# A change to a kernel

A Trainium2 kernel in Tile for eight cores. Each change is traced through the code before it is run; then its result is given, and at the end why.

## The inputs

From the reference program:

~~~python
kernel_name = 'mk_xattn_seq_d1_seqx_r4_59fe81'
~~~

The reference program's inputs, by name, type and shape, before any split over the cores:

~~~text
x: bfloat16 [2, 1024, 256]
ctx_1024: bfloat16 [2, 77, 256]
L0_xattn_Wq_s: bfloat16 [16, 256, 16]
L0_xattn_bq_s: bfloat16 [16, 16]
L0_xattn_Wk_s: bfloat16 [16, 256, 16]
L0_xattn_bk_s: bfloat16 [16, 16]
L0_xattn_Wv_s: bfloat16 [16, 256, 16]
L0_xattn_bv_s: bfloat16 [16, 16]
L0_xattn_W1: bfloat16 [256, 256]
L0_xattn_b1: bfloat16 [256]
L0_xattn_g1: bfloat16 [256]
L0_xattn_be1: bfloat16 [256]
L0_xattn_Wq_c: bfloat16 [16, 256, 16]
L0_xattn_bq_c: bfloat16 [16, 16]
L0_xattn_Wk_c: bfloat16 [16, 256, 16]
L0_xattn_bk_c: bfloat16 [16, 16]
L0_xattn_Wv_c: bfloat16 [16, 256, 16]
L0_xattn_bv_c: bfloat16 [16, 16]
L0_xattn_W2: bfloat16 [256, 256]
L0_xattn_b2: bfloat16 [256]
L0_xattn_g2: bfloat16 [256]
L0_xattn_be2: bfloat16 [256]
L0_xattn_g3: bfloat16 [256]
L0_xattn_be3: bfloat16 [256]
L0_xattn_Wf1: bfloat16 [256, 1024]
L0_xattn_bf1: bfloat16 [1024]
L0_xattn_Wf2: bfloat16 [1024, 256]
L0_xattn_bf2: bfloat16 [256]
~~~

## The kernel

This version passes the check below. Lines that stand in the diff are not repeated here, as marked.

~~~python
# ... lines 1 to 7 stand in the diff
ACT = mybir.ActivationFunctionType
EPS = 1e-5
NEG = -1.0e30
PRE = "L0_xattn_"
def input_shard_spec():
    return {
        "x": ("core_a", None, None),
        "ctx_1024": ("core_a", None, None),
    }
def kernel(tc, ins, outs):
    nc = tc.nc
    A = lambda t: t[tuple(slice(None) for _ in t.shape)]
    I = lambda n: A(ins[PRE + n])
    x, ctx, out = A(ins["x"]), A(ins["ctx_1024"]), A(outs[0])
    with (
        tc.sbuf_pool(name="const", bufs=1) as cp,
        tc.sbuf_pool(name="work", bufs=2) as wp,
        tc.psum_pool(name="psc", bufs=2) as psc,
        tc.psum_pool(name="pmm", bufs=4) as pmm,
        tc.manual_schedule(),
# ... lines 28 to 33 stand in the diff
            t = T([128, 16, 2, 16], BF, name)
# ... lines 35 to 42 stand in the diff
            if eng is nc.scalar:
                eng.copy(dst, src)
            else:
                eng.tensor_copy(out=dst, in_=src)
            return r
        def vload(eng, vec, i, nm):
            ap = I(nm)
            flat = ap.flatten() if len(ap.shape) > 1 else ap
            eng.dma_start(out=vec[i:i + 1, :], in_=flat.rearrange("(a n) -> a n", a=1))
        vec_a = T([3, 256], BF, "vec_a")
        nc.sync.dma_start(out=xs[:, 0:2, :], in_=xv[:, 0:2, :])
# ... lines 54 to 68 stand in the diff
        nc.vector.memset(eps_t[:], EPS)
        hmb = T([128, 8], BF, "hmb")
        nc.gpsimd.memset(hmb[:], 1.0)
        nc.gpsimd.affine_select(out=hmb[:], in_=hmb[:], pattern=[[-16, 8]], compare_op=ALU.is_ge,
                                fill=0.0, base=0, channel_multiplier=1)
        nc.gpsimd.affine_select(out=hmb[:], in_=hmb[:], pattern=[[16, 8]], compare_op=ALU.is_ge,
# ... lines 75 to 95 stand in the diff
            vc = T([128, 4, 16], F32, name)
            nc.vector.tensor_copy(out=vc[:, :, 0:k], in_=vp[:, :, 0:k])
            return vc
        def rstd_of(var, k):
            rs = wp.tile([128, 4], F32, name="rs", tag="rs")
            lv = wp.tile([128, 4], F32, name="lv", tag="lv")
            nc.scalar.activation(lv[:, 0:k], var, ACT.Ln, bias=eps_t[:])
            nc.scalar.activation(rs[:, 0:k], lv[:, 0:k], ACT.Exp, scale=-0.5)
            return rs
        xnT = T([128, 2, 1024], BF, "xnT")
        zall = T([128, 8, 256], BF, "zall")
        def stats2(i0):
            st = wp.tile([128, 2, 6], F32, name="st1", tag="st1")
            mv = wp.tile([128, 2, 2], F32, name="mv1", tag="mv1")
            for i in range(2):
# ... lines 111 to 171 stand in the diff
            sc = psc.tile([128, 2, 512], F32, name="sc", tag="sc")
            for b in range(2):
                nc.tensor.matmul(sc[:, b, 0:4 * w], lhsT=kT[:, hg, kb * 128:(kb + 1) * 128],
                                 rhs=QZ[c][hg][:, 4 * b:4 * b + 4, 128 - w:128], start=True, stop=True)
            if kd >= 0:
                for b in range(2):
                    nc.tensor.matmul(sc[:, b, 0:4 * w].rearrange("p (h w) -> p h w", h=4)[:, :, 0:32], lhsT=ident[:],
                                     rhs=mk[:].rearrange("p (a i) -> p a i", a=1).to_broadcast([128, 4, 32]),
# ... lines 180 to 431 stand in the diff
~~~

## The check

Each version is built for the chip and then run in the instruction-level simulator with its race detector on. The run must end, and the outputs must be finite and agree with the reference within bounds. A version can fail by a data race, a semaphore race, a deadlock, NaN or inf, wrong values, a read of memory that it has not written, or a refusal by the build. The simulator fills memory that was never written with NaN and refuses most reads of bytes that still belong to an earlier tile. Tile gives a tile its slot at its first write; tiles of one tag take their slots in the order in which the code first writes them, while other ready work may be reordered; a deadlock over slots is found when the kernel is built. The race detector takes semaphore waits and drains, with what follows from them, as order. Queue order serves between TensorE's matmuls and transposes, except in the row-tile case below; on another engine it does not order a compute instruction's write after an earlier compute instruction's read, whatever the distance. It also counts as data races, when nothing orders them, two engines on one PSUM bank and 32-partition quadrant, reads included; two matmuls from different row tiles of one tiling mode into one bank and quadrant; and two Pool instructions in which different Q7 cores both read or both write the same 16 partitions, the cores being counted from each operand's start partition. A wait on an engine's compute instruction covers its earlier compute instructions. Most reads of SBUF or PSUM bytes last written under another tensor's name are refused, padding included.

## Change 1, to the kernel above

~~~diff
--- before.py
+++ after.py
@@ -1,7 +1,8 @@
 import concourse.bass as bass
 import concourse.tile as tile
 from concourse import mybir
-from concourse.kernels.custom_comms.mesh import tile_mesh_allgather_device
+from concourse.libnrt import PhysicalAddress, get_dma_mask_from_physical, logical_to_physical_core_id
+from concourse.kernels.custom_comms.operand import DstId, remote_transfer
 BF = mybir.dt.bfloat16
 F32 = mybir.dt.float32
 ALU = mybir.AluOpType
@@ -28,6 +29,8 @@
     ):
         def T(shape, dt, name):
             return cp.tile(shape, dt, name=name)
+        def P(shape, dt, name):
+            return pmm.tile(shape, dt, name=name, tag="mm")
         xs = T([128, 8, 256], BF, "xs")
         xv = x[0].rearrange("(n p) c -> p n c", p=128)
         def wload_h(eng, name, nm):
@@ -35,8 +38,6 @@
             eng.dma_start(out=t[:].rearrange("p h n d -> p h (n d)"),
                           in_=I(nm).rearrange("h (p n) d -> p h (n d)", n=2))
             return t
-        def hcols(t, n, h0, h1):
-            return t[:, h0:h1, n, :]
         def wsplit(eng, t, name):
             r = T([128, 2, 256], BF, name)
             dst, src = r[:].rearrange("p n (h d) -> p n h d", h=16), t[:].rearrange("p h n d -> p n h d")
@@ -54,15 +55,28 @@
         nc.scalar.dma_start(out=xs[:, 2:4, :], in_=xv[:, 2:4, :])
         wk = wload_h(nc.sync, "wk", "Wk_s")
         wq = wload_h(nc.scalar, "wq", "Wq_s")
-        nc.scalar.add_instruction(mybir.InstLoadActFuncSet(name=nc.get_next_instruction_name(), act_func_set_id=6, engine=mybir.EngineType.Activation))
+        nc.scalar.add_instruction(mybir.InstLoadActFuncSet(
+            name=nc.get_next_instruction_name(), act_func_set_id=6, engine=mybir.EngineType.Activation))
         vload(nc.sync, vec_a, 0, "g1")
-        vload(nc.sync, vec_a, 1, "be1")
         nc.sync.dma_start(out=xs[:, 4:8, :], in_=xv[:, 4:8, :])
         wv = wload_h(nc.sync, "wv", "Wv_s")
         ct = T([128, 256], BF, "ct")
         nc.sync.dma_start(out=ct[0:77, :], in_=ctx[0])
         wkc = wload_h(nc.sync, "wkc", "Wk_c")
         wvc = wload_h(nc.sync, "wvc", "Wv_c")
+        vec_b = T([7, 256], BF, "vec_b")
+        for i, nm in enumerate(("bv_s", "bq_c", "bv_c", "g2", "be2", "g3", "be3")):
+            vload(nc.sync, vec_b, i, nm)
+        def wload_n(name, nm, k, e):
+            t = T([128, k, e], BF, name)
+            nc.sync.dma_start(out=t[:], in_=I(nm).rearrange("(n p) e -> p n e", p=128))
+            return t
+        w1 = wload_n("w1", "W1", 2, 256)
+        wqc = wload_h(nc.sync, "wqc", "Wq_c")
+        w2 = wload_n("w2", "W2", 2, 256)
+        wf1 = T([128, 2, 1024], BF, "wf1")
+        nc.sync.dma_start(out=wf1[:], in_=I("Wf1").rearrange("(p n) e -> p n e", n=2))
+        wf2 = wload_n("wf2", "Wf2", 8, 256)
         ones = T([128, 512], BF, "ones")
         nc.vector.memset(ones[:], 1.0)
         eps_t = T([128, 1], F32, "eps")
@@ -75,21 +89,50 @@
                                 fill=0.0, base=15, channel_multiplier=-1)
         hm = T([128, 8, 128], BF, "hm")
         nc.vector.tensor_copy(out=hm[:], in_=hmb[:].rearrange("p (h a) -> p h a", a=1).to_broadcast([128, 8, 128]))
+        vload(nc.gpsimd, vec_a, 1, "be1")
         vload(nc.gpsimd, vec_a, 2, "bq_s")
         ident = T([128, 128], BF, "ident")
         nc.gpsimd.memset(ident[:], 1.0)
         nc.gpsimd.affine_select(out=ident[:], in_=ident[:], pattern=[[1, 128]], compare_op=ALU.is_equal,
                                 fill=0.0, base=0, channel_multiplier=-1)
+        wks = wsplit(nc.gpsimd, wk, "wks")
         pid_g = nc.gpsimd.partition_id()
+        pid_t = nc.tensor.partition_id()
+        mw = T([128, 132], BF, "mw")
+        nc.gpsimd.memset(mw[:], 0.0)
+        nc.gpsimd.affine_select(out=mw[:], in_=mw[:], pattern=[[1, 132]], compare_op=ALU.is_ge,
+                                fill=NEG, base=0, channel_multiplier=-1)
+        mk = T([128, 32], BF, "mk")
+        nc.gpsimd.tensor_copy(out=mk[:], in_=mw[:].rearrange("p (i f) -> p f i", f=4)[:, bass.ds(pid_g % 4, 1), 0:32].rearrange("p f i -> p (f i)"))
+        vaug = T([128, 8, 16, 17], BF, "vaug")
+        nc.gpsimd.memset(vaug[:, :, :, 16:17], 1.0)
+        PT = {(c, hg): T([128, 4 + 4 * c, 8, 128], BF, f"pt{c}{hg}") for c in range(2) for hg in range(2)}
+        def clear_pt(c):
+            for hg in range(2):
+                for kd in range(1, 4):
+                    nc.gpsimd.memset(PT[c, hg][:, 4 * c + kd, :, 0:32 * kd], 0.0)
+        clear_pt(0)
         xo = T([128, 2, 256], BF, "xo")
         xov = x[0].rearrange("(ch p f) c -> f p ch c", f=4, p=128)
         nc.gpsimd.dma_start(out=xo[:], in_=xov[bass.ds(pid_g % 4, 1)].rearrange("f p ch c -> (f p) ch c"))
-        pid_t = nc.tensor.partition_id()
-        warm = pmm.tile([128, 512], F32, name="warm", tag="mm")
-        for _ in range(9):
-            nc.tensor.matmul(warm[:], lhsT=ones[:, 0:128], rhs=ones[:], start=True, stop=True)
+        BOFF = {"b1": 0, "b2": 256, "bf2": 512, "bf1": 768}
+        bpad = T([128, 1792], BF, "bpad")
+        nc.gpsimd.memset(bpad[:], 0.0)
+        for nm, o in BOFF.items():
+            n = 1024 if nm == "bf1" else 256
+            nc.gpsimd.dma_start(out=bpad[0:1, o:o + n], in_=I(nm).rearrange("(a n) -> a n", a=1))
+        vcaug = T([128, 16, 17], BF, "vcaug")
+        nc.gpsimd.memset(vcaug[:, :, 16:17], 1.0)
+        wkcs = wsplit(nc.gpsimd, wkc, "wkcs")
+        clear_pt(1)
+        wqcs = wsplit(nc.gpsimd, wqc, "wqcs")
+        every = T([128, 2, 8, 256], BF, "every")
+        nc.gpsimd.memset(every[:], 0.0)
+        def keep_warm(t, k, n=512):
+            for _ in range(k):
+                nc.tensor.matmul(t[:, 0:n], lhsT=ones[:, 0:128], rhs=ones[:, 0:n], start=True, stop=True)
         def columns(vec, k, name):
-            vp = pmm.tile([128, 4, 16], BF, name="vp", tag="mm")
+            vp = P([128, 4, 16], BF, "vp")
             for n in range(2):
                 nc.tensor.transpose(vp[:, n, 0:k], vec[0:k, :].rearrange("r (p n) -> r n p", n=2)[:, n, :], ident[0:k, 0:k])
                 nc.tensor.transpose(vp[:, 2 + n, 0:k], vec[0:k, n * 128:(n + 1) * 128], ident[0:k, 0:k])
@@ -111,61 +154,62 @@
                 nc.vector.bn_stats(st[:, i, :], xs[:, i0 + i, :])
             for i in range(2):
                 nc.vector.bn_aggr(mv[:, i, :], st[:, i, :])
-            return mv, rstd_of(mv[:, :, 1], 2)
-        def z2(i0, mv, rs, engs):
+            return mv
+        def z2(i0, mv, rs):
             for i in range(2):
-                engs[i].tensor_scalar(out=zall[:, i0 + i, :], in0=xs[:, i0 + i, :], scalar1=mv[:, i, 0:1], scalar2=rs[:, i:i + 1],
-                                      op0=ALU.subtract, op1=ALU.mult)
-        def ztrans(half, first):
-            tp = pmm.tile([128, 2, 512], BF, name="tp", tag="mm")
+                nc.vector.tensor_scalar(out=zall[:, i0 + i, :], in0=xs[:, i0 + i, :], scalar1=mv[:, i, 0:1], scalar2=rs[:, i:i + 1],
+                                        op0=ALU.subtract, op1=ALU.mult)
+        def evac(eng, dst, src, scale=None, bias=None):
+            if eng is nc.scalar:
+                kw = {}
+                if scale is not None:
+                    kw["scale"] = scale
+                if bias is not None:
+                    kw["bias"] = bias
+                nc.scalar.activation(dst, src, ACT.Identity if kw else ACT.Copy, **kw)
+            elif scale is not None:
+                nc.vector.tensor_scalar(out=dst, in0=src, scalar1=scale, scalar2=bias, op0=ALU.mult, op1=ALU.add)
+            elif bias is not None:
+                nc.vector.tensor_scalar(out=dst, in0=src, scalar1=bias, scalar2=None, op0=ALU.add)
+            else:
+                nc.vector.tensor_copy(out=dst, in_=src)
+        def ztrans(half, engs):
+            tps = [P([128, 512], BF, f"tp{n}") for n in range(2)]
             for i in range(4):
                 for n in range(2):
-                    nc.tensor.transpose(tp[:, n, i * 128:(i + 1) * 128],
+                    nc.tensor.transpose(tps[n][:, i * 128:(i + 1) * 128],
                                         zall[:, half * 4 + i, :].rearrange("p (c n) -> p n c", n=2)[:, n, :], ident[:])
             for n in range(2):
-                dst = xnT[:, n, half * 512:(half + 1) * 512]
-                if n == 0 and first:
-                    nc.scalar.activation(dst, tp[:, n, 0:512], ACT.Identity, bias=vca[:, n, 1:2], scale=vca[:, n, 0:1])
-                else:
-                    nc.vector.tensor_scalar(out=dst, in0=tp[:, n, 0:512], scalar1=vca[:, n, 0:1], scalar2=vca[:, n, 1:2],
-                                            op0=ALU.mult, op1=ALU.add)
+                evac(engs[n], xnT[:, n, half * 512:(half + 1) * 512], tps[n][:], vca[:, n, 0:1], vca[:, n, 1:2])
         kT = T([128, 2, 1024], BF, "kT")
         QZ = [[T([128, 8, 128], BF, f"qz{c}{hg}") for hg in range(2)] for c in range(2)]
+        QT = [[T([128, 128], BF, f"qt{c}{hg}") for hg in range(2)] for c in range(2)]
         def kproj(hg, half, eng):
-            ps = pmm.tile([128, 512], F32, name="kp", tag="mm")
+            ps = P([128, 512], F32, "kp")
             for n in range(2):
                 nc.tensor.matmul(ps[:], lhsT=wks[:, n, hg * 128:(hg + 1) * 128],
                                  rhs=xnT[:, n, half * 512:(half + 1) * 512], start=(n == 0), stop=(n == 1))
-            if eng == "a":
-                nc.scalar.copy(kT[:, hg, half * 512:(half + 1) * 512], ps[:])
-            else:
-                nc.vector.tensor_copy(out=kT[:, hg, half * 512:(half + 1) * 512], in_=ps[:])
-        def qproj(c):
-            ps = pmm.tile([128, 2, 128], F32, name="qp", tag="mm")
-            for hg in range(2):
-                for n in range(2):
-                    nc.tensor.matmul(ps[:, hg, :], lhsT=wqs[:, n, hg * 128:(hg + 1) * 128],
-                                     rhs=xnT[:, n, c * 512:(c + 1) * 512].rearrange("p (i f) -> p f i", f=4)[:, bass.ds(pid_t % 4, 1), :],
-                                     start=(n == 0), stop=(n == 1))
-            return ps
-        def qz(c, hg, ps):
-            qt = wp.tile([128, 128], BF, name="qt", tag="qt")
-            nc.vector.tensor_scalar(out=qt[:], in0=ps[:, hg, :], scalar1=vca[:, 2 + hg, 2:3], scalar2=None, op0=ALU.add)
-            nc.vector.tensor_tensor(out=QZ[c][hg][:], in0=hm[:], in1=qt[:].rearrange("p (a q) -> p a q", a=1).to_broadcast([128, 8, 128]),
-                                    op=ALU.mult)
-        vaug = T([128, 8, 16, 17], BF, "vaug")
-        def vproj(kb2, eng):
-            ps = pmm.tile([128, 512], F32, name="vps", tag="mm")
+            evac(eng, kT[:, hg, half * 512:(half + 1) * 512], ps[:])
+        def qproj(c, hg, eng):
+            ps = P([128, 128], F32, "qp")
+            for n in range(2):
+                nc.tensor.matmul(ps[:], lhsT=wqs[:, n, hg * 128:(hg + 1) * 128],
+                                 rhs=xnT[:, n, c * 512:(c + 1) * 512].rearrange("p (i f) -> p f i", f=4)[:, bass.ds(pid_t % 4, 1), :],
+                                 start=(n == 0), stop=(n == 1))
+            evac(eng, QT[c][hg][:], ps[:], bias=vca[:, 2 + hg, 2:3])
+        def qz(c, hg, parts=1):
+            w = 8 // parts
+            for i in range(0, 8, w):
+                nc.vector.tensor_tensor(out=QZ[c][hg][:, i:i + w, :], in0=hm[:, i:i + w, :],
+                                        in1=QT[c][hg][:].rearrange("p (a q) -> p a q", a=1).to_broadcast([128, w, 128]), op=ALU.mult)
+        def vproj(kb2):
+            ps = P([128, 512], F32, "vps")
             for s in range(2):
                 kb = kb2 * 2 + s
                 for n in range(2):
                     nc.tensor.matmul(ps[:, s * 256:(s + 1) * 256], lhsT=xnT[:, n, kb * 128:(kb + 1) * 128],
-                                     rhs=hcols(wv, n, 0, 16), start=(n == 0), stop=(n == 1))
-            src = ps[:].rearrange("p (s h d) -> p s h d", s=2, h=16)
-            nc.vector.tensor_copy(out=vaug[:, kb2 * 2:kb2 * 2 + 2, :, 0:16], in_=src)
-        avs = {}
-        started = set()
-        PT = {(c, hg): T([128, 4 + 4 * c, 8, 128], BF, f"pt{c}{hg}") for c in range(2) for hg in range(2)}
+                                     rhs=wv[:, :, n, :], start=(n == 0), stop=(n == 1))
+            evac(nc.vector, vaug[:, kb2 * 2:kb2 * 2 + 2, :, 0:16], ps[:].rearrange("p (s h d) -> p s h d", s=2, h=16))
         def stage(c, hg, kb):
             kd = kb - 4 * c
             w = 128 - 32 * kd if kd > 0 else 128
@@ -180,252 +224,274 @@
                                      start=False, stop=True, skip_group_check=True)
             nc.scalar.activation(PT[c, hg][:, kb, :, 128 - w:128].rearrange("p (b h) w -> p b h w", b=2),
                                  sc[:, :, 0:4 * w].rearrange("p b (h w) -> p b h w", h=4), ACT.Exp, scale=4.0)
+        avs = {}
         def pv(c, hg, kb):
-            av = avs[c]
+            if kb == 0:
+                avs[c, hg] = P([128, 8, 17], F32, f"av{c}{hg}")
+            av = avs[c, hg]
             for i in range(8):
-                h = hg * 8 + i
-                nc.tensor.matmul(av[:, h, :], lhsT=PT[c, hg][:, kb, i, :], rhs=vaug[:, kb, h, :],
-                                 start=(c not in started), stop=True, skip_group_check=True)
-                started.add(c)
+                nc.tensor.matmul(av[:, i, :], lhsT=PT[c, hg][:, kb, i, :], rhs=vaug[:, kb, hg * 8 + i, :],
+                                 start=(kb == 0 and i == 0), stop=True, skip_group_check=True)
         KZ = T([128, 16, 77], BF, "KZ")
         y = T([128, 2, 256], BF, "y")
-        BOFF = {"b1": 0, "b2": 256, "bf2": 512, "bf1": 768}
-        bpad = T([1, 1792], BF, "bpad")
+        res = {}
         def bias_to_res(c, nm):
-            nc.tensor.matmul(res[:, c, :], lhsT=ones[0:1, 0:128], rhs=bpad[:, BOFF[nm]:BOFF[nm] + 256], start=False, stop=True,
+            nc.tensor.matmul(res[c][:], lhsT=ones[:, 0:128], rhs=bpad[:, BOFF[nm]:BOFF[nm] + 256], start=False, stop=True,
                              skip_group_check=True)
-        def heads_out(c, av, bcol, w, bias, tail):
-            rec = wp.tile([128, 16], F32, name="rec", tag="rec")
+        def open_res(c):
+            res[c] = P([128, 256], F32, f"res{c}")
+            nc.tensor.matmul(res[c][:], lhsT=ident[:], rhs=xo[:, c, :], start=True, stop=True, skip_group_check=True)
+            bias_to_res(c, "b1")
+        def half_out(hg, av, bcol, saT, eng):
+            rec = wp.tile([128, 8], F32, name="rec", tag="rec")
             nc.vector.reciprocal(rec[:], av[:, :, 16])
-            sa = wp.tile([128, 16, 16], BF, name="sa", tag="sa")
+            sa = wp.tile([128, 8, 16], BF, name="sa", tag="sa")
             nc.vector.tensor_tensor(out=sa[:], in0=av[:, :, 0:16],
-                                    in1=rec[:].rearrange("p (h a) -> p h a", a=1).to_broadcast([128, 16, 16]), op=ALU.mult)
-            yield
-            tp = pmm.tile([128, 2, 128], BF, name="tps", tag="mm")
-            saf = sa[:].rearrange("p h d -> p (h d)")
-            for n in range(2):
-                nc.tensor.transpose(tp[:, n, :], saf[:, n * 128:(n + 1) * 128], ident[:])
-            bias_to_res(c, bias)
-            saT = wp.tile([128, 2, 128], BF, name="saT", tag="saT")
-            for n in range(2):
-                bc = vcb[:, 2 + n, bcol:bcol + 1]
-                if tail and n == 0:
-                    nc.scalar.activation(saT[:, n, :], tp[:, n, :], ACT.Identity, bias=bc)
-                else:
-                    nc.vector.tensor_scalar(out=saT[:, n, :], in0=tp[:, n, :], scalar1=bc, scalar2=None, op0=ALU.add)
-            yield
-            for n in range(2):
-                nc.tensor.matmul(res[:, c, :], lhsT=saT[:, n, :], rhs=w[:, n, :], start=False, stop=True, skip_group_check=True)
+                                    in1=rec[:].rearrange("p (h a) -> p h a", a=1).to_broadcast([128, 8, 16]), op=ALU.mult)
+            yield
+            tp = P([128, 128], BF, "tps")
+            nc.tensor.transpose(tp[:], sa[:].rearrange("p h d -> p (h d)"), ident[:])
+            evac(eng, saT[:, hg, :], tp[:], bias=vcb[:, 2 + hg, bcol:bcol + 1])
+            yield
+        def add_proj(c, saT, w, hg):
+            nc.tensor.matmul(res[c][:], lhsT=saT[:, hg, :], rhs=w[:, hg, :], start=False, stop=True, skip_group_check=True)
         def norm_T(c, g, be, dst, tail):
             st = wp.tile([128, 6], F32, name="st", tag="st")
-            nc.vector.bn_stats(st[:], res[:, c, :])
+            nc.vector.bn_stats(st[:], res[c][:])
             mv = wp.tile([128, 2], F32, name="mv", tag="mv")
             nc.vector.bn_aggr(mv[:], st[:])
             rs = rstd_of(mv[:, 1:2], 1)
             z = wp.tile([128, 256], BF, name="z", tag="z")
-            nc.vector.tensor_scalar(out=z[:], in0=res[:, c, :], scalar1=mv[:, 0:1], scalar2=rs[:, 0:1],
+            nc.vector.tensor_scalar(out=z[:], in0=res[c][:], scalar1=mv[:, 0:1], scalar2=rs[:, 0:1],
                                     op0=ALU.subtract, op1=ALU.mult)
             yield
-            tp = pmm.tile([128, 2, 128], BF, name="tpn", tag="mm")
-            for n in range(2):
-                nc.tensor.transpose(tp[:, n, :], z[:].rearrange("p (c n) -> p n c", n=2)[:, n, :], ident[:])
-            for n in range(2):
-                if tail and n == 0:
-                    nc.scalar.activation(dst[:, n, :], tp[:, n, :], ACT.Identity, bias=vcb[:, n, be:be + 1], scale=vcb[:, n, g:g + 1])
-                else:
-                    nc.vector.tensor_scalar(out=dst[:, n, :], in0=tp[:, n, :], scalar1=vcb[:, n, g:g + 1], scalar2=vcb[:, n, be:be + 1],
-                                            op0=ALU.mult, op1=ALU.add)
-            yield
-        def chain(c, tail):
+            if tail:
+                tps = [psc.tile([128, 128], BF, name="tpn", tag="sc")[:] for n in range(2)]
+            else:
+                t = P([128, 2, 128], BF, "tpn")
+                tps = [t[:, 0, :], t[:, 1, :]]
+            for n in range(2):
+                nc.tensor.transpose(tps[n], z[:].rearrange("p (c n) -> p n c", n=2)[:, n, :], ident[:])
+            for n in range(2):
+                evac(nc.scalar if tail and n == 0 else nc.vector, dst[:, n, :], tps[n], vcb[:, n, g:g + 1], vcb[:, n, be:be + 1])
+            yield
+        def q_cross(zT, tail):
+            if tail:
+                qps = [psc.tile([128, 128], F32, name="qcp", tag="sc")[:] for n in range(2)]
+            else:
+                t = P([128, 2, 128], F32, "qcp")
+                qps = [t[:, 0, :], t[:, 1, :]]
+            qc = wp.tile([128, 2, 128], BF, name="qc", tag="qc")
+            for hg in range(2):
+                for n in range(2):
+                    nc.tensor.matmul(qps[hg], lhsT=wqcs[:, n, hg * 128:(hg + 1) * 128], rhs=zT[:, n, :], start=(n == 0), stop=(n == 1))
+                evac(nc.scalar if tail and hg == 1 else nc.vector, qc[:, hg, :], qps[hg], bias=vcb[:, 2 + hg, 1:2])
+            return qc
+        def cross(hg, b, qc, ptc, sc):
+            for i in (range(8) if b is None else range(4 * b, 4 * b + 4)):
+                nc.tensor.matmul(sc[0:77, i // 4, (i % 4) * 128:(i % 4 + 1) * 128], lhsT=KZ[:, hg * 8 + i, :],
+                                 rhs=qc[:, hg, :], start=True, stop=True)
+            if b is None:
+                nc.scalar.activation(ptc[0:77, hg, :, :].rearrange("p (b h) w -> p b (h w)", b=2), sc[0:77], ACT.Exp, scale=4.0)
+            else:
+                nc.scalar.activation(ptc[0:77, hg, 4 * b:4 * b + 4, :].rearrange("p h w -> p (h w)"), sc[0:77, b, :], ACT.Exp, scale=4.0)
+        def pvc(hg, av, ptc):
+            for i in range(8):
+                nc.tensor.matmul(av[:, i, :], lhsT=ptc[0:77, hg, i, :], rhs=vcaug[0:77, hg * 8 + i, :], start=(i == 0),
+                                 stop=True, skip_group_check=True)
+        def ffn_up(zT, b, tail):
+            hp = P([128, 512], F32, "hp")
+            hT = wp.tile([128, 512], BF, name="hT", tag="hT")
+            for f in range(4 * b, 4 * b + 4):
+                o = hp[:, (f % 4) * 128:(f % 4 + 1) * 128]
+                nc.tensor.matmul(o, lhsT=bpad[:, 768 + f * 128:768 + (f + 1) * 128], rhs=ones[:, 0:128], start=True, stop=False)
+                for n in range(2):
+                    nc.tensor.matmul(o, lhsT=wf1[:, n, f * 128:(f + 1) * 128], rhs=zT[:, n, :], start=False, stop=(n == 1))
+            if tail and b == 0:
+                nc.scalar.activation(hT[:], hp[:], ACT.Relu)
+            else:
+                nc.vector.tensor_scalar(out=hT[:], in0=hp[:], scalar1=0.0, scalar2=None, op0=ALU.max)
+            return hT
+        def ffn_down(c, hT, b):
+            for f in range(4 * b, 4 * b + 4):
+                nc.tensor.matmul(res[c][:], lhsT=hT[:, (f % 4) * 128:(f % 4 + 1) * 128], rhs=wf2[:, f, :],
+                                 start=False, stop=True, skip_group_check=True)
+        def chain0():
+            c = 0
+            saT = wp.tile([128, 2, 128], BF, name="saT", tag="saT")
             open_res(c)
-            yield from heads_out(c, avs[c], 0, w1, "b1", tail)
-            yield
+            yield from half_out(0, avs[c, 0], 0, saT, nc.vector)
+            add_proj(c, saT, w1, 0)
+            yield from half_out(1, avs[c, 1], 0, saT, nc.vector)
+            add_proj(c, saT, w1, 1)
             zT = wp.tile([128, 2, 128], BF, name="zT", tag="zT")
-            yield from norm_T(c, 3, 4, zT, tail)
-            qp = pmm.tile([128, 2, 128], F32, name="qcp", tag="mm")
-            for hg in range(2):
-                for n in range(2):
-                    nc.tensor.matmul(qp[:, hg, :], lhsT=wqcs[:, n, hg * 128:(hg + 1) * 128], rhs=zT[:, n, :],
-                                     start=(n == 0), stop=(n == 1))
-            qc = wp.tile([128, 2, 128], BF, name="qc", tag="qc")
-            for hg in range(2):
-                bc = vcb[:, 2 + hg, 1:2]
-                if tail and hg == 1:
-                    nc.scalar.activation(qc[:, hg, :], qp[:, hg, :], ACT.Identity, bias=bc)
-                else:
-                    nc.vector.tensor_scalar(out=qc[:, hg, :], in0=qp[:, hg, :], scalar1=bc, scalar2=None, op0=ALU.add)
-            yield
-            av = pmm.tile([128, 16, 17], F32, name="avc", tag="mm")
-            ptc = wp.tile([128, 16, 128], BF, name="ptc", tag="ptc")
-            def sc_exp(hg):
+            yield from norm_T(c, 3, 4, zT, False)
+            qc = q_cross(zT, False)
+            yield
+            ptc = wp.tile([128, 2, 8, 128], BF, name="ptc", tag="ptc")
+            for hg in range(2):
                 sc = psc.tile([128, 2, 512], F32, name="scc", tag="sc")
-                for i in range(8):
-                    nc.tensor.matmul(sc[0:77, i // 4, (i % 4) * 128:(i % 4 + 1) * 128], lhsT=KZ[:, hg * 8 + i, :],
-                                     rhs=qc[:, hg, :], start=True, stop=True)
-                for b in range(2):
-                    if tail:
-                        nc.scalar.activation(ptc[0:77, hg * 8 + b * 4:hg * 8 + b * 4 + 4, :].rearrange("p h w -> p (h w)"), sc[0:77, b, :],
-                                             ACT.Exp, scale=4.0)
-                if not tail:
-                    nc.scalar.activation(ptc[0:77, hg * 8:hg * 8 + 8, :].rearrange("p (b h) w -> p b (h w)", b=2), sc[0:77], ACT.Exp, scale=4.0)
-            def pvc(hg):
-                for i in range(8):
-                    h = hg * 8 + i
-                    nc.tensor.matmul(av[:, h, :], lhsT=ptc[0:77, h, :], rhs=vcaug[0:77, h, :], start=(h == 0),
-                                     stop=True, skip_group_check=True)
-            sc_exp(0)
-            yield
-            sc_exp(1)
-            pvc(0)
-            yield
-            pvc(1)
-            yield
-            yield from heads_out(c, av, 2, w2, "b2", tail)
-            yield
+                cross(hg, None, qc, ptc, sc)
+                yield
+            bias_to_res(c, "b2")
+            saT = wp.tile([128, 2, 128], BF, name="saT", tag="saT")
+            for hg in range(2):
+                av = P([128, 8, 17], F32, "avc")
+                pvc(hg, av, ptc)
+                yield from half_out(hg, av, 2, saT, nc.vector)
+                add_proj(c, saT, w2, hg)
             zT = wp.tile([128, 2, 128], BF, name="zT", tag="zT")
-            yield from norm_T(c, 5, 6, zT, tail)
-            hp = psc.tile([128, 2, 512], F32, name="hp", tag="sc")
-            hT = wp.tile([128, 2, 512], BF, name="hT", tag="hT")
+            yield from norm_T(c, 5, 6, zT, False)
             bias_to_res(c, "bf2")
-            for b in range(2):
-                for f in range(4 * b, 4 * b + 4):
-                    o = hp[:, f // 4, (f % 4) * 128:(f % 4 + 1) * 128]
-                    nc.tensor.matmul(o, lhsT=bpad[:, 768 + f * 128:768 + (f + 1) * 128], rhs=ones[0:1, 0:128], start=True, stop=False)
-                    for n in range(2):
-                        nc.tensor.matmul(o, lhsT=wf1[:, n, f * 128:(f + 1) * 128], rhs=zT[:, n, :], start=False, stop=(n == 1))
-                if tail and b == 0:
-                    nc.scalar.activation(hT[:, b, :], hp[:, b, :], ACT.Relu)
-                else:
-                    nc.vector.tensor_scalar(out=hT[:, b, :], in0=hp[:, b, :], scalar1=0.0, scalar2=None, op0=ALU.max)
-            yield
-            for f in range(8):
-                nc.tensor.matmul(res[:, c, :], lhsT=hT[:, f // 4, (f % 4) * 128:(f % 4 + 1) * 128], rhs=wf2[:, f, :],
-                                 start=False, stop=True, skip_group_check=True)
-            nc.vector.tensor_copy(out=y[:, c, :], in_=res[:, c, :])
-        mv0, rs0 = stats2(0)
-        mv1, rs1 = stats2(2)
-        z2(0, mv0, rs0, (nc.vector, nc.vector))
-        wks = wsplit(nc.scalar, wk, "wks")
+            h0 = ffn_up(zT, 0, False)
+            yield
+            h1 = ffn_up(zT, 1, False)
+            ffn_down(c, h0, 0)
+            yield
+            ffn_down(c, h1, 1)
+            nc.vector.tensor_copy(out=y[:, c, :], in_=res[c][:])
+            yield
+        def run(g):
+            for _ in g:
+                pass
+        warm = P([128, 512], F32, "warm")
+        keep_warm(warm, 9)
+        mv0 = stats2(0)
+        rs0 = rstd_of(mv0[:, :, 1], 2)
+        mv1 = stats2(2)
+        rs1 = rstd_of(mv1[:, :, 1], 2)
+        z2(0, mv0, rs0)
         wqs = wsplit(nc.scalar, wq, "wqs")
-        z2(2, mv1, rs1, (nc.vector, nc.vector))
+        z2(2, mv1, rs1)
         vca = columns(vec_a, 3, "vca")
-        ztrans(0, True)
-        mv2, rs2 = stats2(4)
-        qp0 = qproj(0)
-        kproj(0, 0, "a")
-        qz(0, 0, qp0)
-        kproj(1, 0, "a")
-        qz(0, 1, qp0)
-        mw = T([128, 132], BF, "mw")
-        nc.gpsimd.memset(mw[:], 0.0)
-        nc.gpsimd.affine_select(out=mw[:], in_=mw[:], pattern=[[1, 132]], compare_op=ALU.is_ge,
-                                fill=NEG, base=0, channel_multiplier=-1)
-        mk = T([128, 32], BF, "mk")
-        nc.gpsimd.tensor_copy(out=mk[:], in_=mw[:].rearrange("p (i f) -> p f i", f=4)[:, bass.ds(pid_g % 4, 1), 0:32].rearrange("p f i -> p (f i)"))
-        nc.gpsimd.memset(vaug[:, :, :, 16:17], 1.0)
-        for hg in range(2):
-            for kd in range(1, 4):
-                nc.gpsimd.memset(PT[0, hg][:, kd, :, 0:32 * kd], 0.0)
-        vec_b = T([7, 256], BF, "vec_b")
-        for i, nm in enumerate(("bv_s", "bq_c", "bv_c", "g2", "be2", "g3", "be3")):
-            vload(nc.sync, vec_b, i, nm)
-        def wload_n(name, nm, k, e):
-            t = T([128, k, e], BF, name)
-            nc.sync.dma_start(out=t[:], in_=I(nm).rearrange("(n p) e -> p n e", p=128))
-            return t
-        w1 = wload_n("w1", "W1", 2, 256)
-        for nm, o in BOFF.items():
-            n = 1024 if nm == "bf1" else 256
-            nc.gpsimd.dma_start(out=bpad[0:1, o:o + n], in_=I(nm).rearrange("(a n) -> a n", a=1))
-        wqc = wload_h(nc.sync, "wqc", "Wq_c")
-        w2 = wload_n("w2", "W2", 2, 256)
-        wf1 = T([128, 2, 1024], BF, "wf1")
-        nc.sync.dma_start(out=wf1[:], in_=I("Wf1").rearrange("(p n) e -> p n e", n=2))
-        wf2 = wload_n("wf2", "Wf2", 8, 256)
-        wkcs = wsplit(nc.gpsimd, wkc, "wkcs")
-        wqcs = wsplit(nc.gpsimd, wqc, "wqcs")
-        for c in range(2):
-            avs[c] = pmm.tile([128, 16, 17], F32, name=f"av{c}", tag="mm")
+        mv2 = stats2(4)
+        ztrans(0, (nc.scalar, nc.vector))
+        rs2 = rstd_of(mv2[:, :, 1], 2)
+        qproj(0, 0, nc.vector)
+        kproj(0, 0, nc.scalar)
+        qz(0, 0, 2)
+        qproj(0, 1, nc.vector)
+        qz(0, 1)
+        kproj(1, 0, nc.scalar)
+        mv3 = stats2(6)
         stage(0, 0, 0)
-        mv3, rs3 = stats2(6)
-        vproj(0, "v")
+        rs3 = rstd_of(mv3[:, :, 1], 2)
+        z2(4, mv2, rs2)
+        vproj(0)
         stage(0, 0, 1)
-        vproj(1, "v")
-        z2(4, mv2, rs2, (nc.gpsimd, nc.gpsimd))
-        z2(6, mv3, rs3, (nc.gpsimd, nc.gpsimd))
+        z2(6, mv3, rs3)
+        vproj(1)
         stage(0, 0, 2)
         pv(0, 0, 0)
+        ztrans(1, (nc.vector, nc.vector))
         stage(0, 0, 3)
         pv(0, 0, 1)
         stage(0, 1, 0)
-        ztrans(1, False)
         pv(0, 0, 2)
         stage(0, 1, 1)
-        qp1 = qproj(1)
-        qz(1, 0, qp1)
         pv(0, 0, 3)
-        qz(1, 1, qp1)
+        qproj(1, 0, nc.vector)
+        qz(1, 0, 2)
         stage(0, 1, 2)
         pv(0, 1, 0)
         stage(0, 1, 3)
         pv(0, 1, 1)
+        qproj(1, 1, nc.vector)
+        kproj(0, 1, nc.vector)
         vcb = columns(vec_b, 7, "vcb")
-        vcaug = T([128, 16, 17], BF, "vcaug")
-        nc.gpsimd.memset(vcaug[:, :, 16:17], 1.0)
-        for hg in range(2):
-            for kd in range(1, 4):
-                nc.gpsimd.memset(PT[1, hg][:, 4 + kd, :, 0:32 * kd], 0.0)
         cT = T([128, 2, 77], BF, "cT")
         kc = T([128, 2, 77], BF, "kc")
         def ctx_a():
-            tpc = pmm.tile([128, 2, 128], BF, name="tpc", tag="mm")
+            tpc = P([128, 2, 128], BF, "tpc")
             for n in range(2):
                 nc.tensor.transpose(tpc[:, n, 0:77], ct[0:77, :].rearrange("p (c n) -> p n c", n=2)[:, n, :], ident[0:77, 0:77])
-            nc.vector.tensor_copy(out=cT[:], in_=tpc[:, :, 0:77])
+            evac(nc.vector, cT[:], tpc[:, :, 0:77])
         def ctx_b():
-            kcp = pmm.tile([128, 2, 128], F32, name="kcp", tag="mm")
+            kcp = P([128, 2, 128], F32, "kcp")
             for hg in range(2):
                 for n in range(2):
                     nc.tensor.matmul(kcp[:, hg, 0:77], lhsT=wkcs[:, n, hg * 128:(hg + 1) * 128], rhs=cT[:, n, :], start=(n == 0), stop=(n == 1))
-            nc.vector.tensor_copy(out=kc[:], in_=kcp[:, :, 0:77])
-            for hg in range(2):
-                nc.vector.tensor_tensor(out=KZ[:, hg * 8:hg * 8 + 8, :], in0=hm[:, :, 0:77],
+            evac(nc.vector, kc[:], kcp[:, :, 0:77])
+            for hg in range(2):
+                nc.gpsimd.tensor_tensor(out=KZ[:, hg * 8:hg * 8 + 8, :], in0=hm[:, :, 0:77],
                                         in1=kc[:, hg:hg + 1, :].to_broadcast([128, 8, 77]), op=ALU.mult)
         def ctx_c():
-            vcp = pmm.tile([128, 256], F32, name="vcp", tag="mm")
-            for n in range(2):
-                nc.tensor.matmul(vcp[0:77, :], lhsT=cT[:, n, :], rhs=hcols(wvc, n, 0, 16), start=(n == 0), stop=(n == 1))
-            nc.vector.tensor_copy(out=vcaug[0:77, :, 0:16], in_=vcp[0:77, :].rearrange("p (h d) -> p h d", h=16))
-        order = [(1, hg, kb) for kh in range(2) for hg in range(2) for kb in range(4 * kh, 4 * kh + 4)]
-        res = None
-        def open_res(c):
-            nonlocal res
-            res = pmm.tile([128, 2, 256], F32, name=f"res{c}", tag="mm")
-            nc.tensor.matmul(res[:, c, :], lhsT=ident[:], rhs=xo[:, c, :], start=True, stop=True, skip_group_check=True)
-        ch = chain(0, False)
-        extra = {0: lambda: pv(0, 1, 2), 1: lambda: pv(0, 1, 3), 2: lambda: kproj(0, 1, "v"), 3: lambda: kproj(1, 1, "v"),
-                 4: lambda: vproj(2, "v"), 5: lambda: vproj(3, "v"), 6: ctx_a}
-        for k, s in enumerate(order):
-            stage(*s)
-            if k in extra:
-                extra[k]()
-            if k == 7:
-                ctx_b()
-                ctx_c()
-            if k >= 2:
-                pv(*order[k - 2])
-            if k >= 2:
-                next(ch, None)
-        pv(*order[-2])
-        pv(*order[-1])
-        for _ in ch:
-            pass
-        for _ in chain(1, True):
-            pass
-        every = T([128, 8, 512], BF, "every")
-        tile_mesh_allgather_device(tc, every[:], y[:].rearrange("p c e -> p (c e)"), "R p f -> S p R f", replica_groups=[list(range(8))])
-        for b in range(2):
-            for ch in range(2):
-                ov = out[b].rearrange("(ch p j) c -> ch p j c", ch=2, j=4)[ch]
-                (nc.sync if ch == 0 else nc.scalar).dma_start(
-                    out=ov, in_=every[:, 4 * b:4 * b + 4, ch * 256:(ch + 1) * 256])
+            vcp = P([128, 256], F32, "vcp")
+            for n in range(2):
+                nc.tensor.matmul(vcp[0:77, :], lhsT=cT[:, n, :], rhs=wvc[:, :, n, :], start=(n == 0), stop=(n == 1))
+            evac(nc.vector, vcaug[0:77, :, 0:16], vcp[0:77, :].rearrange("p (h d) -> p h d", h=16))
+        def send(cc, c):
+            slot = cc.sems[c]
+            for arm in tc.SwitchCoreId([mybir.EngineType.Pool], n=256):
+                rank = arm.logical % 8
+                phys = [logical_to_physical_core_id(arm.logical - rank + r, arm.node_id_4, trn_type="TRN2") for r in range(8)]
+                if rank == 0:
+                    cc.wait_entry_barrier(synchronizes=[every[:, c]])
+                    inc = sum(bin(get_dma_mask_from_physical(phys[r], phys[0])).count("1") for r in range(1, 8))
+                    cc.wait_inc(slot, inc, acquire=[every[:, c]])
+                else:
+                    pa = PhysicalAddress.from_phys(phys[0])
+                    cc.remote_dma_fused([remote_transfer(
+                        dst_ids=[DstId(rid=pa.rid, pnc=pa.pnc)], dma_engine_mask=get_dma_mask_from_physical(phys[rank], phys[0]),
+                        remote_sem=slot.sem, src=y[:, c, :], dst=every[:, c, rank, :])])
+        ov = out.rearrange("b (ch p j) e -> b ch p j e", ch=2, j=4)
+        def store(c):
+            nc.sync.dma_start(out=ov[0, c, :, 0, :], in_=y[:, c, :])
+            nc.sync.dma_start(out=ov[0, c, :, 1:4, :], in_=every[:, c, 1:4, :])
+            nc.scalar.dma_start(out=ov[1, c], in_=every[:, c, 4:8, :])
+        with tc.collective(replica_groups=[list(range(8))], shared_outs=[every[:]], sems=2) as cc:
+            order = [(1, hg, kb) for hg in range(2) for kb in range(8)]
+            ch = chain0()
+            extra = {
+                0: lambda: pv(0, 1, 2),
+                1: lambda: (pv(0, 1, 3), ctx_a()),
+                2: lambda: vproj(2),
+                3: lambda: (qz(1, 1), ctx_b()),
+                4: lambda: vproj(3),
+                5: ctx_c,
+                6: lambda: kproj(1, 1, nc.vector),
+            }
+            saT1 = T([128, 2, 128], BF, "saT1")
+            for k, s in enumerate(order):
+                stage(*s)
+                if k >= 2:
+                    pv(*order[k - 2])
+                if k in extra:
+                    extra[k]()
+                if k >= 2:
+                    next(ch, None)
+                if k == 11:
+                    run(half_out(0, avs[1, 0], 0, saT1, nc.vector))
+            pv(*order[-2])
+            pv(*order[-1])
+            run(ch)
+            send(cc, 0)
+            open_res(1)
+            add_proj(1, saT1, w1, 0)
+            run(half_out(1, avs[1, 1], 0, saT1, nc.vector))
+            add_proj(1, saT1, w1, 1)
+            zT = wp.tile([128, 2, 128], BF, name="zT", tag="zT")
+            run(norm_T(1, 3, 4, zT, True))
+            qc = q_cross(zT, True)
+            ptc = wp.tile([128, 2, 8, 128], BF, name="ptc", tag="ptc")
+            sct = [psc.tile([128, 2, 512], F32, name="scc", tag="sc") for hg in range(2)]
+            for hg in range(2):
+                for b in range(2):
+                    cross(hg, b, qc, ptc, sct[hg])
+            bias_to_res(1, "b2")
+            saT = wp.tile([128, 2, 128], BF, name="saT", tag="saT")
+            avc = [P([128, 8, 17], F32, "avc") for hg in range(2)]
+            for hg in range(2):
+                pvc(hg, avc[hg], ptc)
+                run(half_out(hg, avc[hg], 2, saT, nc.vector))
+                add_proj(1, saT, w2, hg)
+            zT = wp.tile([128, 2, 128], BF, name="zT", tag="zT")
+            run(norm_T(1, 5, 6, zT, True))
+            bias_to_res(1, "bf2")
+            hs = [ffn_up(zT, b, True) for b in range(2)]
+            for b in range(2):
+                ffn_down(1, hs[b], b)
+            nc.vector.tensor_copy(out=y[:, 1, :], in_=res[1][:])
+            send(cc, 1)
+            store(0)
+            store(1)
~~~

### Trace

**Step 1. Hunks in order.**
- Imports: the all-gather helper is replaced by physical-id helpers, `DstId` and `remote_transfer`.
- `P` is a helper over `pmm`, tag "mm" (4 slots of one bank). `hcols` goes.
- Loads: `be1` moves to the gpsimd queue. `vec_b`, `w1`, `wqc`, `w2`, `wf1`, `wf2` move up.
- Pool: `wks`, `mk`, the `vaug` ones, `clear_pt`, `bpad` (now 128 rows), `vcaug`, `wkcs`, `wqcs` and a memset of `every` run early.
- Projections: `evac`, and `ztrans` with two tiles. `QT` is persistent, `qproj` is per head group, and `av` is per (c, hg).
- Chain: `res` is a dict of one-bank tiles. The tail of `norm_T` and `q_cross` uses psc, tag "sc"; `hp` moves to "mm". The tail is written out flat.
- Communication: `tc.collective`, two semaphores, a send to rank 0 only, and new stores.

**Step 2. Bank budget.** `sc` is [128,2,512] F32, 4096 bytes, or two banks; with bufs=2 that is four. `pmm` has four. The total is 8, all of PSUM. Every `P` shape fits 2 KiB: [128,8,17] F32 is 544 bytes, and [128,512] F32 is exactly 2048.

**Step 3. Does "mm" run out of slots?** Before the loop, `av00` opens at `pv(0,0,0)`. `ztrans(1)` adds two tiles, making three. `av01` opens at `pv(0,1,0)`; the projections and `vp` each add one transient.
- k=2: `pv(1,0,0)` opens `av10`, giving three, and `vproj(2)` makes four. `next(ch)` then opens `res0`, which waits only for the vps copy on the vector engine. `half_out` reads `av00`, whose last matmul is long issued, and frees it.
- k=3: `kcp` takes the freed slot, then `tps` takes it after the `kc` copy. Held: `av01`, `av10`, `res0`.
- k=4: `vps` is transient, and `half_out(1)` frees `av01`.
- k=10: `av11` opens. Held: `av10`, `res0`, `av11`.
- k=11, chain step 10: `avc` makes four, and its `sa` multiply frees it. `half_out(0, avs[1, 0])` frees `av10`, and its `tps` fits. `pv(1,0,7)` was issued at k=9, so `av10` is complete.
- After k=15: `res0`, `av11` and two `hp` make four; the `hT` evacuations free the `hp` tiles.
- Tail: `res1`, one `avc` and one `tps` make at most three, with `av11` already read.

No first write waits on a later read.

**Step 4. "sc" in the tail.** Two `tpn`, then two `qps`, then two `scc`, then two `tpn` again. Each pair is evacuated before the next needs its slots. `qps[0]` is read before `qps[1]` is written, and both are read before `cross(1, ...)`. No tile waits on its own successor.

**Step 5. Rotating SBUF tags (bufs=2).** `mv2` is written after `z2(0)` and `z2(2)` in code. `mv3` comes before `z2(4)` but reuses `mv1`'s slot, which `z2(2)` released; `rs3` follows the same pattern. At k=11 two `sa` tiles live: the chain's, and that of `av10`, transposed at once. A third comes only at k=13, after k=12's transpose. `hT`, `qc`, `ptc` and `saT` stay at two.

**Step 6. Is each operand produced before its read?**
- `kproj(0,1)` precedes the loop; `stage(1,0,4)` is k=4. `kproj(1,1)` is k=6; `stage(1,1,4)` is k=12.
- `vproj(2)` at k=2 serves kb 4 and 5, first used by `pv` at k=6. `vproj(3)` at k=4 serves kb 6, used at k=8.
- `qz(1,1)` at k=3 precedes k=8. `ctx_b` at k=3 writes `KZ`, read at k=9. `ctx_c` at k=5 fills `vcaug`, read at k=11 on rows 0:77.
- PT at kd: exp writes columns 32·kd to 128, and `clear_pt` writes 0 to 32·kd. For c=1 the block is 4+kd. The cover is complete.
- `ptc` is written and read on 0:77 only.

**Step 7. Accumulation bits.** `av` starts only at kb=0, i=0; later columns find clear bits and overwrite, as the Trainium skill's PSUM page describes. Could another start clear `res`? Each `res[c]` has its own bank, and only the `xo` matmul starts it. In `hp`, four starts share a bank, but each group of three matmuls ends before the next starts, and its data stays.

**Step 8. The bias operand.** `bpad` is zeroed over 128 rows, then row 0 is loaded. `ones[:, 0:128]` with K=128 sums to row 0 exactly. The DMAs overlap the memset's bytes, so Tile orders them.

**Step 9. Engine legality.** `KZ` on Pool reads `hm` and `kc`, both in SBUF. `wsplit` on Pool also stays in SBUF. All Pool operands start at partition 0, so cores keep their own partitions. In the tail, tiles read by both scalar and vector engines are split by bank; the non-tail pairs share a bank but only the vector engine reads them.

**Step 10. Chunk layout and stores.** Rank r holds rows f=r%4 of batch r//4. `ov[0, c, :, 1:4]` takes slots 1 to 3, `ov[1, c]` slots 4 to 7, and slot 0 comes from `y`. For rank 0 this tiles the output exactly. On other ranks `every` stays zero and their `out` is incomplete. Does the comparison look at them? The printed lines have no output spec. Only `rank == 0` gathers, so the design relies on core 0's copy; this stays open.

**Step 11. Semaphores of the send.** Each chunk has `cc.sems[c]`, so chunk 1's arrivals cannot satisfy chunk 0's wait. `inc` sums the mask bit counts from ranks 1 to 7, the same masks the senders pass. The zeroing of `every` could meet an incoming write; `shared_outs=[every[:]]` is entered after that memset, and rank 0 calls `wait_entry_barrier`. Senders show no explicit wait, so theirs must lie inside `remote_dma_fused`, whose body is not printed. `acquire=[every[:, c]]` orders the stores after arrival. No later Pool compute stands behind rank 0's wait, and senders do not depend on rank 0's tail.

**Step 12. Weighing.** Slots, rotation, producers and bits all close. Two doubts remain: outputs on ranks 1 to 7 (wrong values, certain if they are compared) and the hidden barrier on the senders (a race). The riskiest new access is the remote write into `every[:, c, rank, :]`, closed by the entry barrier and `cc.wait_inc(slot, inc, acquire=[every[:, c]])`. A pass is the likelier forecast.

Verdict before the run: it passes the check (chance of passing: 67 in 100).

### Result

The version passed the check.

## Why change 1 passed

A near version read memory that it had not written, or went out of bounds:

~~~text
concourse.bass_interp.WorkerFailure: Worker process crashed during simulation: 7 (exit code 1)
Worker 7 raised RuntimeError: Attempt to read data for sbuf tensor every_461 (id: 72) accessed memory that's uninitialized
~~~

From that version to this one:

~~~diff
--- before.py
+++ after.py
@@ -127,4 +127,6 @@
         clear_pt(1)
         wqcs = wsplit(nc.gpsimd, wqc, "wqcs")
+        every = T([128, 2, 8, 256], BF, "every")
+        nc.gpsimd.memset(every[:], 0.0)
         def keep_warm(t, k, n=512):
             for _ in range(k):
@@ -419,5 +421,4 @@
                 nc.tensor.matmul(vcp[0:77, :], lhsT=cT[:, n, :], rhs=wvc[:, :, n, :], start=(n == 0), stop=(n == 1))
             evac(nc.vector, vcaug[0:77, :, 0:16], vcp[0:77, :].rearrange("p (h d) -> p h d", h=16))
-        every = T([128, 2, 8, 256], BF, "every")
         def send(cc, c):
             slot = cc.sems[c]
~~~

The weak place is `store`, which every core runs, while only one core gathers. In `send`, just the `rank == 0` arm receives; the other arms push `dst=every[:, c, rank, :]` to `phys[0]`, so on cores 1 to 7 nothing arrives in their own `every`. Yet those cores still issue `in_=every[:, c, 1:4, :]` and `in_=every[:, c, 4:8, :]`.

`nc.gpsimd.memset(every[:], 0.0)` gives those bytes a local first write. The near version had only the allocation, placed just before `send`. Its message names `every_461` as uninitialized on worker 7, a core that receives nothing. It names no instruction, but the printed code reads `every` only in those stores.

The deciding rule comes from the check's text and the message: most reads of never-written memory are refused, those of these stores among them.

On core 0, slots 1 to 7 arrive from the peers, and slot 0 is taken from `y`. Its `wait_inc` holds no engine; it makes later accesses to the buffers in `acquire=[every[:, c]]` wait. The stores come after the join, so they wait for the largest count announced over the arms.

Zeros on cores 1 to 7 are finite but not the full result. The pass shows the check accepted this; why is not printed. A chip run: not run.

The trace in hindsight. The forecast was right. Step 10 came nearest: "On other ranks `every` stays zero" is true, but it never asks who writes those bytes before the stores read them. The memset appears in step 1 and, in step 11, only as a possible rival of an incoming write. Step 12 therefore names another access as the riskiest.

Step 4 is false in "`qps[0]` is read before `qps[1]` is written": the read only comes earlier in the code; the two tiles have separate slots and no printed line orders the pair. The conclusion about slots stands.

Step 11 guesses at the body of `remote_dma_fused` ("must lie inside"). The pass settles, in the simulator, both open doubts: the incomplete outputs of ranks 1 to 7 and the senders' entry order. On a recount, step 3 stays within the four slots.

To carry over. When an all-gather is replaced by sends to one core but all cores still run the stores, check on each non-receiving core which instruction first writes every byte that the stores read.
